# A change to a kernel

A Trainium2 kernel in Tile for eight cores. Each change is traced through the code before it is run; then its result is given, and at the end why.

## The inputs

From the reference program:

~~~python
kernel_name = 'mk_macaron_d1_jaxref_r8_9aa959'
~~~

The reference program's inputs, by name, type and shape, before any split over the cores:

~~~text
L0_attn_x: bfloat16 [8, 512, 128]
L0_attn_w_q: bfloat16 [128, 128]
L0_attn_w_k: bfloat16 [128, 32]
L0_attn_w_v: bfloat16 [128, 32]
L0_attn_w_o: bfloat16 [128, 128]
L0_ffn_ln1_w: bfloat16 [128]
L0_ffn_ln1_b: bfloat16 [128]
L0_ffn_w_qkv: bfloat16 [128, 384]
L0_ffn_w_proj: bfloat16 [128, 128]
L0_ffn_ln2_w: bfloat16 [128]
L0_ffn_ln2_b: bfloat16 [128]
L0_ffn_gate_w: bfloat16 [128, 8]
L0_ffn_gate_b: bfloat16 [8]
L0_ffn_w1: bfloat16 [8, 128, 512]
L0_ffn_w2: bfloat16 [8, 512, 128]
~~~

## The kernel

This version passes the check below.

~~~python
import numpy as np
from concourse import mybir, bass
from concourse.mybir import AluOpType as A, ActivationFunctionType as F
S, D, NT = 512, 128, 4
NE, HID = 8, 512
EPS = 1e-5
F32, F16, B16 = mybir.dt.float32, mybir.dt.float16, mybir.dt.bfloat16
SCALE = 1.0 / np.sqrt(8.0)
SHIFT = 50.0
RLO, RHI = 1e-30, 1e30
def input_shard_spec():
    return {"L0_attn_x": (("core_a", "core_b", "hbm"), None, None)}
def _consts():
    c = np.zeros((128, 132 + 1024), np.float32)
    c[:, :128] = np.eye(128)
    p = np.arange(128)
    for j in range(4):
        c[:, 128 + j] = (p % 32) // 8 == j
    pos = (4 * np.arange(128)[None, :] + np.arange(4)[:, None]).reshape(-1).astype(np.float64)
    inv = 1.0 / 10000.0 ** (np.arange(4) * 2.0 / 8)
    fr = pos[None, :] * inv[p % 4][:, None]
    c[:, 132:644] = np.cos(fr)
    c[:, 644:1156] = np.sin(fr)
    return c.astype(np.float16)
def kernel(tc, ins, outs):
    nc = tc.nc
    V, G, T, SC = nc.vector, nc.gpsimd, nc.tensor, nc.scalar
    PS = bass.MemoryType.PSUM
    ctab = nc.inline_tensor(_consts(), name="ctab")
    x_in = ins["L0_attn_x"]
    with tc.tile_pool(name="const", bufs=1) as cp, tc.tile_pool(name="work", bufs=3) as wp, \
         tc.tile_pool(name="pexp", bufs=24) as pp, tc.tile_pool(name="small", bufs=4) as sp, \
         tc.tile_pool(name="ps_s", bufs=3, space=PS) as pss, \
         tc.tile_pool(name="ps_m", bufs=1, space=PS) as psm:
        Q1, Q2 = nc.sync, nc.scalar
        xb = cp.tile([128, NT, D], B16, name="xb")
        Q1.dma_start(out=xb[:], in_=x_in[0].rearrange("(p t) d -> p t d", t=NT))
        cst = cp.tile([128, 132], F16, name="cst")
        Q2.dma_start(out=cst[:], in_=ctab[:, 0:132])
        wqkv = cp.tile([128, 384], B16, name="wqkv")
        Q2.dma_start(out=wqkv[:], in_=ins["L0_ffn_w_qkv"][:, :])
        def col(q, name):
            t = cp.tile([128, 1], B16, name=name + "_c")
            q.dma_start(out=t[:], in_=ins[name][:].rearrange("(p o) -> p o", o=1))
            return t
        ln1w, ln1b = col(Q1, "L0_ffn_ln1_w"), col(Q1, "L0_ffn_ln1_b")
        ln2w, ln2b = col(Q1, "L0_ffn_ln2_w"), col(Q1, "L0_ffn_ln2_b")
        wproj = cp.tile([128, D], B16, name="wproj")
        Q1.dma_start(out=wproj[:], in_=ins["L0_ffn_w_proj"][:, :])
        gw = cp.tile([128, NE], B16, name="gw")
        Q1.dma_start(out=gw[:], in_=ins["L0_ffn_gate_w"][:, :])
        gb = cp.tile([1, NE], B16, name="gb")
        Q1.dma_start(out=gb[:], in_=ins["L0_ffn_gate_b"][:].rearrange("(o e) -> o e", o=1))
        w1 = cp.tile([128, NE, HID], B16, name="w1")
        w2 = cp.tile([128, NE, 4, D], B16, name="w2")
        Q1.dma_start(out=w1[:], in_=ins["L0_ffn_w1"].rearrange("e d h -> d e h"))
        Q1.dma_start(out=w2[:], in_=ins["L0_ffn_w2"].rearrange("e (p c) d -> p e c d", c=4))
        awq = cp.tile([128, 128], B16, name="awq")
        awk = cp.tile([128, 32], B16, name="awk")
        awv = cp.tile([128, 32], B16, name="awv")
        awo = cp.tile([128, 128], B16, name="awo")
        rope = cp.tile([128, 1024], F16, name="rope")
        Q1.dma_start(out=awq[:], in_=ins["L0_attn_w_q"][:, :])
        Q1.dma_start(out=awk[:], in_=ins["L0_attn_w_k"][:, :])
        Q1.dma_start(out=awv[:], in_=ins["L0_attn_w_v"][:, :])
        Q1.dma_start(out=awo[:], in_=ins["L0_attn_w_o"][:, :])
        Q1.dma_start(out=rope[:], in_=ctab[:, 132:1156])
        ident = cst[:, 0:128]
        maskj = cst[:, 128:132]
        cosT, sinT = rope[:, 0:512], rope[:, 512:1024]
        neghalf = cp.tile([128, 2], F32, name="neghalf")
        V.memset(neghalf[:], -0.5)
        zero16 = cp.tile([128, 512], F16, name="zero16")
        V.memset(zero16[:], 0.0)
        iota8 = cp.tile([128, NE], F32, name="iota8")
        for e in range(NE):
            V.memset(iota8[:, e : e + 1], float(e))
        m2 = [psm.tile([128, 512], F32, name=f"m{k}") for k in range(2)]
        for w_ in range(14):
            T.matmul(m2[1][:], lhsT=zero16[:, 0:128], rhs=zero16[:], start=True, stop=True)
        ones1 = cp.tile([1, 128], F16, name="ones1")
        V.memset(ones1[:], 1.0)
        ln1w32 = cp.tile([128, 1], F32, name="ln1w32")
        V.tensor_copy(out=ln1w32[:], in_=ln1w[:])
        ln2w32 = cp.tile([128, 1], F32, name="ln2w32")
        G.tensor_copy(out=ln2w32[:], in_=ln2w[:])
        ln2b32 = cp.tile([128, 1], F32, name="ln2b32")
        G.tensor_copy(out=ln2b32[:], in_=ln2b[:])
        wf = cp.tile([128, 384], F16, name="wf")
        V.tensor_scalar(out=wf[:], in0=wqkv[:], scalar1=ln1w32[:], scalar2=None, op0=A.mult)
        bqp = m2[0][:]
        T.matmul(bqp[:, 0:1], lhsT=wqkv[:, 0:128], rhs=ln1b[:], start=True, stop=True)
        T.matmul(bqp[:, 128:256], lhsT=ln1b[:].to_broadcast([128, 128]), rhs=wqkv[:, 256:384], start=True, stop=True)
        bq = cp.tile([128, 1], F32, name="bq")
        V.tensor_copy(out=bq[:], in_=bqp[:, 0:1])
        bv = cp.tile([128, 128], F32, name="bv")
        V.tensor_copy(out=bv[:], in_=bqp[:, 128:256])
        ob = cp.tile([128, NT, D], B16, name="ob")
        rcs = cp.tile([128, 3, NT, 16], F32, name="rcs")
        wk_r = cp.tile([128, 4, 4, 8], B16, name="wk_r")
        wqs = cp.tile([128, 16, 2, 4], B16, name="wqs")
        wks = cp.tile([128, 4, 4, 2, 4], B16, name="wks")
        kv4 = awk[:].rearrange("p (g c) -> p g c", g=4)
        for j in range(4):
            G.tensor_copy(out=wk_r[:, :, j, :], in_=kv4)
        q4 = awq[:].rearrange("p (h u c) -> p h u c", h=16, u=2)
        G.tensor_scalar(out=wqs[:, :, 0, :], in0=q4[:, :, 1, :], scalar1=-1.0, scalar2=0.0, op0=A.mult, op1=A.add)
        G.tensor_copy(out=wqs[:, :, 1, :], in_=q4[:, :, 0, :])
        k4 = awk[:].rearrange("p (g u c) -> p g u c", g=4, u=2)
        for j in range(4):
            G.tensor_scalar(out=wks[:, :, j, 0, :], in0=k4[:, :, 1, :], scalar1=-1.0, scalar2=0.0, op0=A.mult, op1=A.add)
            G.tensor_copy(out=wks[:, :, j, 1, :], in_=k4[:, :, 0, :])
        wk_r2 = wk_r[:].rearrange("p g j c -> p (g j c)")
        wqs2 = wqs[:].rearrange("p h u c -> p (h u c)")
        wks2 = wks[:].rearrange("p g j u c -> p (g j u c)")
        class Att:
            pass
        atts = []
        for i in range(3):
            a = Att()
            a.q = cp.tile([128, NT, 128], F16, name=f"q{i}")
            a.k = cp.tile([128, 4, NT, 128], F16, name=f"k{i}")
            a.nv = 4 if i == 1 else 16
            a.vx = cp.tile([128, NT, a.nv + 2, 10], F16, name=f"v{i}")
            a.v = a.vx[:, :, 0 : a.nv]
            a.vf = a.vx[:].rearrange("p t h c -> p t (h c)")
            G.memset(a.vx[:].bitcast(F32)[:, :, :, 4:5], 0.0)
            G.memset(a.vx[:, :, a.nv :, 0:8], 0.0)
            G.memset(a.v[:, :, :, 8:9], 1.0)
            a.ffn = i != 1
            a.shift = SHIFT if a.ffn else 0.0
            a.res = {}
            a.idx = i
            atts.append(a)
        class Model:
            pe = act = dve = 0.0
            slots = [0.0, 0.0]
            sbuf = [0.0, 0.0, 0.0]
            acc = [0.0, 0.0, 0.0]
            next_ps = None
            cal = []
            steal = False
            suffix = ""
            cols = {4: 4000}
            light = False
            nsb = 0
        M = Model()
        INF = 1e9
        TICK, T0, WARM = 3.413, 16.4, 3060
        def warm():
            return M.cols.get(int((M.pe + T0) / TICK) - 1, 0) >= WARM
        def pe_add(cost, cols, k=1.62):
            f = 1.0 if warm() else k
            n = int((M.pe + T0) / TICK)
            M.cols[n] = M.cols.get(n, 0) + cols
            M.pe += cost * f
            return cost * f
        def ring():
            k = M.nsb % 3
            M.nsb += 1
            t_, M.sbuf[k] = M.sbuf[k], INF
            return ("s", k, pss.tile([128, 2, 4, 128], F32, tag="s", name="ps"), t_)
        def alloc():
            k = min(range(2), key=lambda j: M.slots[j])
            if M.slots[k] > M.pe + 0.03 and M.steal:
                sl = M.next_ps or (ring() if M.sbuf[M.nsb % 3] <= M.pe + 0.03 else None)
                if sl is not None:
                    M.next_ps = None
                    return sl
            M.slots[k] = INF
            return ("m", k)
        def release(sl, at):
            (M.slots if sl[0] == "m" else M.sbuf)[sl[1]] = at
        def book(base, dur):
            at = base
            M.cal = [c for c in M.cal if c[1] > M.pe - 1.0]
            if dur > 0.0:
                for b0, b1 in M.cal:
                    if at + dur <= b0:
                        break
                    at = max(at, b1)
                M.cal = sorted(M.cal + [(at, at + dur)])
            return at
        class Chain:
            def __init__(self, gen, key, ready, prio):
                self.gen, self.key, self.ready, self.prio = gen, key, ready, prio
                self.need, self.kind, self.npe, self.n = 0, "pe", 0.3, 0
        def stats(src, double, w, k, mvs):
            st = sp.tile([128, 6], F32, tag="st")
            V.bn_stats(out=st[:], in_=src)
            V.bn_aggr(out=mvs, in_=st[:])
            V.tensor_scalar(out=w[:, k : k + 1], in0=mvs[:, 1:2], scalar1=EPS, scalar2=None, op0=A.add)
            if double:
                V.tensor_scalar(out=w[:, k + 1 : k + 2], in0=mvs[:, 1:2], scalar1=1.0 + EPS, scalar2=EPS * EPS, op0=A.mult, op1=A.add)
        def rsqrt(src, double):
            n = 2 if double else 1
            mv = sp.tile([128, 2], F32, tag="mv")
            w = sp.tile([128, 2], F32, tag="w")
            stats(src, double, w, 0, mv)
            rs = sp.tile([128, 2], F32, tag="rs")
            G.tensor_tensor(out=rs[:, 0:n], in0=w[:, 0:n], in1=neghalf[:, 0:n], op=A.pow)
            return mv[:], rs[:]
        def norm(src, mv, rs, k):
            xh = wp.tile([128, 128], F16, tag="xh", bufs=5)
            V.tensor_scalar(out=xh[:], in0=src, scalar1=mv[:, 0:1], scalar2=rs[:, k : k + 1], op0=A.subtract, op1=A.mult)
            return xh
        def mt(k, n=None):
            ap = m2[k[1]][:] if k[0] == "m" else k[2][:, 0].rearrange("p j q -> p (j q)")
            return ap if n is None else ap[:, 0 : n * 128].rearrange("p (a q) -> p a q", a=n)
        def evac(out, src, dur, scale=None, bias=None):
            if M.steal:
                SC.activation(out=out, in_=src, func=F.Identity, scale=1.0 if scale is None else scale, bias=0.0 if bias is None else bias)
                M.act = max(M.act, M.pe + 0.3) + dur
                return 0.0
            if scale is None and bias is None:
                V.tensor_copy(out=out, in_=src)
            elif scale is None:
                V.tensor_scalar(out=out, in0=src, scalar1=bias, scalar2=None, op0=A.add)
            else:
                V.tensor_scalar(out=out, in0=src, scalar1=scale, scalar2=bias, op0=A.mult, op1=A.add)
            return dur
        def trans(xh, k):
            pt = mt(k).bitcast(F16)
            T.transpose(pt[:, 0:128], xh[:], ident)
            return pt
        def qkv(a, t, src, mv, rs, head):
            xh = norm(src, mv, rs, 1 if a.ffn else 0)
            av = None
            if a.ffn:
                av = wp.tile([128, 128], F32, tag="av", bufs=5)
                G.tensor_scalar(out=av[:], in0=src, scalar1=mv[:, 0:1], scalar2=rs[:, 0:1], op0=A.subtract, op1=A.mult)
            a.res[t] = (src, av)
            yield head[0], head[1], head[2], head[3], 1, "pe", 0.15
            sl = alloc()
            pt = trans(xh, sl)
            xT = wp.tile([128, 128], F16, tag="xT")
            d_ = evac(xT[:], pt[:, 0:128], 0.2)
            yield 0.1, d_, 0.55, [sl], 1, "pe", 0.25
            sl = alloc()
            pq = mt(sl, 4)
            mk = maskj.unsqueeze(2).to_broadcast([128, 4, 128])
            if a.ffn:
                T.matmul(pq[:, 1], lhsT=wf[:, 128:256], rhs=xT[:], start=True, stop=True)
                T.matmul(pq[:, 0], lhsT=wf[:, 0:128], rhs=xT[:], start=True, stop=True)
                T.matmul(pq[:, 2], lhsT=xT[:], rhs=wf[:, 256:384], start=True, stop=True)
                if t == 0 and a.idx == 0:
                    SC.activation(out=a.q[:, t], in_=pq[:, 0], func=F.Identity, bias=bq[:], scale=1.0)
                else:
                    evac(a.q[:, t], pq[:, 0], 0.25, bias=bq[:])
                V.tensor_tensor(out=a.k[:, :, t], in0=pq[:, 1:2].to_broadcast([128, 4, 128]), in1=mk, op=A.mult)
                V.tensor_tensor(out=a.v[:, t, :, 0:8], in0=pq[:, 2].rearrange("p (h c) -> p h c", h=16), in1=bv[:].rearrange("p (h c) -> p h c", h=16), op=A.add)
                yield 0.3, 1.05, 1.2, [sl], 0, "end", 0
            else:
                cs = cosT[:, t * 128 : t * 128 + 128]
                sn = sinT[:, t * 128 : t * 128 + 128]
                kr = wp.tile([128, 128], F16, tag="kr")
                for n_, w_ in enumerate((awq[:], wqs2, wk_r2, wks2)):
                    T.matmul(pq[:, n_], lhsT=w_, rhs=xT[:], start=True, stop=True)
                c1 = wp.tile([128, 2, 128], F32, tag="c1")
                c2 = wp.tile([128, 2, 128], F32, tag="c2")
                p4 = pq.rearrange("p (a b) q -> p a b q", b=2)
                V.tensor_tensor(out=c1[:], in0=p4[:, :, 0], in1=cs.unsqueeze(1).to_broadcast([128, 2, 128]), op=A.mult)
                V.tensor_tensor(out=c2[:], in0=p4[:, :, 1], in1=sn.unsqueeze(1).to_broadcast([128, 2, 128]), op=A.mult)
                V.tensor_tensor(out=kr[:], in0=c1[:, 1], in1=c2[:, 1], op=A.add)
                V.tensor_tensor(out=a.q[:, t], in0=c1[:, 0], in1=c2[:, 0], op=A.add)
                V.tensor_tensor(out=a.k[:, :, t], in0=kr[:].unsqueeze(1).to_broadcast([128, 4, 128]), in1=mk, op=A.mult)
                yield 0.4, 1.4, 0.3, [sl], 1, "pe", 0.1
                sl = alloc()
                pv_ = mt(sl)[:, 0:32].rearrange("p (h c) -> p h c", h=4)
                T.matmul(mt(sl)[:, 0:32], lhsT=xT[:], rhs=awv[:], start=True, stop=True)
                V.tensor_copy(out=a.v[:, t, :, 0:8], in_=pv_)
                yield 0.05, 0.1, 1.6, [sl], 0, "end", 0
        def scores(a, t, kt):
            sl = [M.next_ps or ring(), ring()]
            M.next_ps = None
            for j in range(4):
                for g in range(4):
                    T.matmul(sl[g // 2][2][:, g % 2, j], lhsT=a.k[32 * g : 32 * g + 32, j, kt], rhs=a.q[32 * g : 32 * g + 32, t], start=True, stop=True)
            return sl
        def expo(a, ps):
            pe = pp.tile([128, 2, 4, 128], B16, tag="pe")
            SC.activation(out=pe[:], in_=ps[:], func=F.Exp, bias=-a.shift, scale=SCALE)
            return pe
        def post(i, t):
            a = atts[i]
            src, av = a.res[t]
            sl = alloc()
            acc = mt(sl).rearrange("p (h c) -> p h c", h=16)
            for n_ in range(4):
                kt, pes, _ = done[i, t][n_]
                for h in range(16):
                    T.matmul(acc[:, h, 0:30], lhsT=pes[h // 8][:, (h // 4) % 2, h % 4], rhs=a.vf[:, kt, 10 * (h if a.ffn else h // 4) : 10 * (h if a.ffn else h // 4) + 30],
                             start=n_ == 0 and h == 0, stop=n_ == 3 and h == 15, skip_group_check=True)
                M.light = True
                if n_ < 3:
                    yield 0.27, 0.0, ("at", done[i, t][n_ + 1][2]), [], 0, "pe", 0.3
            rc = rcs[:, i, t]
            V.reciprocal(out=rc, in_=acc[:, :, 8])
            y16 = wp.tile([128, 128], F16, tag="y16")
            V.tensor_tensor(out=y16[:].rearrange("p (h c) -> p h c", h=16), in0=acc[:, :, 0:8],
                            in1=rc.unsqueeze(2).to_broadcast([128, 16, 8]), op=A.mult)
            yield 0.3, 0.4, 0.95, [sl], 1, "pe", 0.15
            sl = alloc()
            py = trans(y16, sl)
            yT = wp.tile([128, 128], F16, tag="yT")
            d_ = evac(yT[:], py[:, 0:128], 0.2)
            yield 0.1, d_, 0.55, [sl], 1, "pe", 0.15
            sl = alloc()
            z = mt(sl)
            T.matmul(z[:, 0:128], lhsT=yT[:], rhs=(wproj if a.ffn else awo)[:], start=True, stop=True)
            rn = cp.tile([128, 128], F32, name=f"rn{i}_{t}{M.suffix}")
            last = [0.1, 1.0, 2.6, [sl]]
            if a.ffn:
                f = wp.tile([128, 128], F32, tag="f")
                V.tensor_tensor(out=f[:], in0=z[:, 0:128], in1=av[:], op=A.add)
                mv, rs = rsqrt(f[:], False)
                xh = norm(f[:], mv, rs, 0)
                hf_ = wp.tile([128, 128], F32, tag="hf")
                G.tensor_scalar(out=hf_[:], in0=f[:], scalar1=0.5, scalar2=0.0, op0=A.mult, op1=A.add)
                base = wp.tile([128, 128], F32, tag="base", bufs=4)
                G.tensor_tensor(out=base[:], in0=hf_[:], in1=src, op=A.add)
                yield 0.1, 0.9, 2.5, [sl], 1, "pe", 0.15
                sl = alloc()
                pt = trans(xh, sl)
                xg = wp.tile([128, 1, 128], F16, tag="xg", bufs=4)
                d_ = evac(xg[:, 0], pt[:, 0:128], 0.25, scale=ln2w32[:], bias=ln2b32[:])
                yield 0.1, d_, 0.65, [sl], 1, "pe", 0.15
                sl = alloc()
                pg = mt(sl)
                T.matmul(pg[:, 0:8], lhsT=xg[:, 0], rhs=gw[:], start=True, stop=False)
                T.matmul(pg[:, 0:8], lhsT=ones1[:], rhs=gb[:], start=False, stop=True)
                mx = sp.tile([128, 8], F32, tag="mx")
                ix = sp.tile([128, 8], mybir.dt.uint32, tag="ix")
                V.max(out=mx[:], in_=pg[:, 0:8])
                V.max_index(out=ix[:], in_max=mx[:], in_values=pg[:, 0:8])
                oh = sp.tile([128, 8], F16, tag="oh")
                V.tensor_tensor(out=oh[:], in0=iota8[:], in1=ix[:, 0:1].to_broadcast([128, 8]), op=A.is_equal)
                oq = sp.tile([128, 8], F32, tag="oq")
                G.tensor_scalar(out=oq[:], in0=oh[:], scalar1=0.25, scalar2=0.0, op0=A.mult, op1=A.add)
                yield 0.1, 0.3, 1.0, [sl], 1, "pe", 0.3
                xe = wp.tile([128, NE, 128], F16, tag="xe")
                for hf in range(2):
                    sl = alloc()
                    pm = mt(sl, 4)
                    for e in range(4):
                        T.matmul(pm[:, e], lhsT=oh[:, 4 * hf + e : 4 * hf + e + 1].to_broadcast([128, 128]), rhs=ident, start=True, stop=True)
                    V.tensor_tensor(out=xe[:, 4 * hf : 4 * hf + 4], in0=pm, in1=xg[:].to_broadcast([128, 4, 128]), op=A.mult)
                    yield 0.3, 0.6, 0.2 if hf == 0 else 1.0, [sl], 1, "pe", 0.28 if hf == 0 else 0.27
                hs = wp.tile([128, 4, 128], F16, tag="hs")
                h2 = wp.tile([128, 4, 128], F16, tag="h2")
                for c2_ in range(2):
                    sl = alloc()
                    ph = mt(sl, 2)
                    for cc_ in range(2):
                        c = 2 * c2_ + cc_
                        for e in range(NE):
                            T.matmul(ph[:, cc_], lhsT=w1[:, e, c::4], rhs=xe[:, e], start=e == 0, stop=e == NE - 1)
                            if e == 3 or (e == 7 and cc_ == 0):
                                yield 0.27, 0.0, 0.0, [], 0, "pe", 0.27
                    hs_, h2_ = hs[:, 2 * c2_ : 2 * c2_ + 2], h2[:, 2 * c2_ : 2 * c2_ + 2]
                    d_ = evac(hs_, ph, 0.33)
                    release(sl, M.pe + 1.0)
                    V.tensor_tensor(out=h2_, in0=hs_, in1=hs_, op=A.mult)
                    G.tensor_scalar(out=h2_, in0=h2_, scalar1=0.044715, scalar2=1.0, op0=A.mult, op1=A.add)
                    G.tensor_tensor(out=h2_, in0=h2_, in1=hs_, op=A.mult)
                    if c2_ == 0:
                        yield 0.27, 0.2 + d_, 0.0, [], 1, "pe", 0.27
                yield 0.27, 0.2 + d_, 2.1, [], 0, "act", 0.52
                th = wp.tile([128, 512], F16, tag="th")
                SC.activation(out=th[:], in_=h2[:].rearrange("p c q -> p (c q)"), func=F.Tanh, scale=0.7978845608028654)
                gl = wp.tile([128, 4, 128], F16, tag="gl")
                V.scalar_tensor_tensor(out=gl[:].rearrange("p c q -> p (c q)"), in0=th[:], scalar=1.0, in1=hs[:].rearrange("p c q -> p (c q)"), op0=A.add, op1=A.mult)
                yield 0.52, 0.6, 0.95, [], 1, "pe", 0.27
                ym = wp.tile([128, NE, 128], F16, tag="ym")
                for hf in range(2):
                    sl = alloc()
                    py2 = mt(sl, 4)
                    for c in range(4):
                        T.matmul(py2, lhsT=gl[:, c], rhs=w2[:, 4 * hf : 4 * hf + 4, c, :], start=c == 0, stop=c == 3)
                        if c < 3:
                            yield 0.27, 0.0, 0.0, [], 0, "pe", 0.27
                    V.tensor_tensor(out=ym[:, 4 * hf : 4 * hf + 4], in0=py2, in1=oq[:, 4 * hf : 4 * hf + 4].unsqueeze(2).to_broadcast([128, 4, 128]), op=A.mult)
                    yield 0.27, 0.6, 0.0 if hf == 0 else 1.0, [sl], 1, "pe", 0.27 if hf == 0 else 0.55
                sl = alloc()
                for e in range(NE):
                    T.matmul(mt(sl)[:, 0:128], lhsT=ident, rhs=ym[:, e], start=e == 0, stop=e == NE - 1)
                V.tensor_tensor(out=rn[:] if i < 2 else ob[:, t], in0=mt(sl)[:, 0:128], in1=base[:], op=A.add)
                last = [0.55, 0.8, 2.4, [sl]]
            else:
                V.tensor_tensor(out=rn[:], in0=z[:, 0:128], in1=src, op=A.add)
            if i < 2:
                mv, rs = rsqrt(rn[:], atts[i + 1].ffn)
                yield from qkv(atts[i + 1], t, rn[:], mv, rs, last)
            else:
                yield last[0], last[1], last[2], last[3], 0, "end", 0
        mask32 = cp.tile([128, 4], F32, name="mask32")
        V.tensor_copy(out=mask32[:], in_=maskj)
        rdy = {}
        chains = []
        todo = {i: [(t, kt) for t in range(4) for kt in range(4)] for i in range(3)}
        done = {(i, t): [] for i in range(3) for t in range(4)}
        every = [cp.tile([128, 8, D], B16, name=f"every{t}") for t in range(NT)]
        coll = []
        checked = []
        def opened(co, dst):
            if not co:
                cm = tc.collective(replica_groups=[list(range(8))], shared_outs=[e_[:] for e_ in dst], sems=len(dst))
                co.extend([cm, cm.__enter__()])
        def send(t):
            cc = coll[1]
            inc = cc.remote_dma_broadcast_einops(every[t][:], ob[:, t], remote_sem=cc.sems[t], repeat="R p f -> S p R f")
            cc.wait_inc(cc.sems[t], inc, acquire=[every[t][:]])
            nc.sync.dma_start(out=outs[0].rearrange("r (p t) d -> p r t d", t=NT)[:, :, t], in_=every[t][:])
        def run(ch):
            kind = ch.kind
            ready = ch.ready
            ch.n += 1
            try:
                cost, dve, lat, rel, need, nkind, npe = next(ch.gen)
            except StopIteration:
                chains.remove(ch)
                return
            if kind == "act":
                st = max(M.act, ready)
                M.act = st + cost
                base = M.act + 0.2
            else:
                pe_add(cost, 480 if M.light else cost * 1900)
                M.light = False
                base = M.pe + 0.25
            d0 = book(base, dve)
            M.dve = d0 + dve
            for s_ in rel:
                release(s_, d0 + dve + 0.15)
            ch.ready = max(M.pe, lat[1]) if isinstance(lat, tuple) else d0 + lat - 0.25
            ch.need, ch.kind, ch.npe = need, nkind, npe
            if nkind == "end":
                rdy[ch.key] = ch.ready
                chains.remove(ch)
                for _ in ch.gen:
                    pass
                if ch.key[0] == 3:
                    send(ch.key[1])
        ones32 = cp.tile([128, 1], F16, name="ones32")
        V.memset(ones32[:], 1.0)
        flag = cp.tile([1, 1], mybir.dt.int32, name="flag")
        fmine = cp.tile([128, 2], B16, name="fmine")
        fall = cp.tile([128, 8, 2], B16, name="fall")
        def guard():
            n = 3 * NT * 16
            r2 = rcs[:].rearrange("p i t h -> p (i t h)")
            lo = wp.tile([128, n], F16, tag="lo")
            cnt = sp.tile([128, 1], F32, tag="cnt")
            c16 = sp.tile([128, 1], F16, tag="c16")
            V.tensor_scalar(out=lo[:], in0=r2, scalar1=RLO, scalar2=None, op0=A.is_ge)
            V.scalar_tensor_tensor(out=lo[:], in0=r2, scalar=RHI, in1=lo[:], op0=A.is_le, op1=A.mult)
            V.reduce_sum(out=cnt[:], in_=lo[:], axis=mybir.AxisListType.X)
            V.tensor_copy(out=c16[:], in_=cnt[:])
            yield 0.0, 1.0, 1.0, [], 1, "pe", 0.05
            sl = alloc()
            T.matmul(mt(sl)[:, 0:1], lhsT=c16[:].to_broadcast([128, 128]), rhs=ones32[:], start=True, stop=True)
            V.tensor_scalar(out=fmine[:], in0=mt(sl)[:, 0:1].to_broadcast([128, 2]), scalar1=float(128 * n) - 0.5, scalar2=None, op0=A.is_lt)
            yield 0.03, 0.1, 0.5, [sl], 0, "end", 0
            opened(coll, every + [fall])
            cc = coll[1]
            inc = cc.remote_dma_broadcast_einops(fall[:], fmine[:], remote_sem=cc.sems[NT], repeat="R p f -> S p R f")
            cc.wait_inc(cc.sems[NT], inc, acquire=[fall[:]])
            V.reduce_max(out=flag[:], in_=fall[0:1].rearrange("p r f -> p (r f)"), axis=mybir.AxisListType.X)
        def exact():
            M.steal, M.suffix = False, "x"
            M.slots = [0.0, 0.0]
            M.next_ps = None
            def drain(gen):
                for y_ in gen:
                    for s_ in y_[3]:
                        release(s_, 0.0)
            for t in range(NT):
                drain(qkv(atts[0], t, xb[:, t], mv4[:, t], rs4[:, t], (0.0, 0.0, 0.0, [])))
            for i in range(3):
                a = atts[i]
                for t in range(NT):
                    pes = [[pp.tile([128, 2, 4, 128], B16, tag="pe", name="pe") for _ in range(2)] for _ in range(NT)]
                    for h in range(16):
                        g, j = h // 4, h % 4
                        T.matmul(m2[0][:], lhsT=a.q[32 * g : 32 * g + 32, t], rhs=a.k[32 * g : 32 * g + 32, j], start=True, stop=True)
                        mx = sp.tile([128, 1], F32, tag="rmax")
                        V.reduce_max(out=mx[:], in_=m2[0][:], axis=mybir.AxisListType.X)
                        nm = sp.tile([128, 1], F32, tag="nmax")
                        V.tensor_scalar(out=nm[:], in0=mx[:], scalar1=-SCALE, scalar2=None, op0=A.mult)
                        ex = wp.tile([128, 512], F16, tag="ex")
                        SC.activation(out=ex[:], in_=m2[0][:], func=F.Exp, bias=nm[:], scale=SCALE)
                        pt = m2[1][:].bitcast(F16)
                        for kt in range(NT):
                            T.transpose(pt[:, kt * 128 : kt * 128 + 128], ex[:, kt * 128 : kt * 128 + 128], ident)
                        for kt in range(NT):
                            V.tensor_copy(out=pes[kt][h // 8][:, g % 2, j], in_=pt[:, kt * 128 : kt * 128 + 128])
                    done[i, t] = [(kt, pes[kt], 0.0) for kt in range(NT)]
                    drain(post(i, t))
        def run_act(limit):
            for ch in sorted(chains, key=lambda c: c.ready):
                if ch.kind == "act" and ch.ready <= limit:
                    run(ch)
        def filler(gap):
            n = int(min(gap, 4.0) / (0.14 if warm() else 0.215))
            if M.next_ps is None and M.sbuf[M.nsb % 3] <= M.pe:
                M.next_ps = ring()
            if M.next_ps is not None:
                dst = M.next_ps[2][:, 0, 0:2].rearrange("p j q -> p (j q)")
            else:
                k = min(range(2), key=lambda j: M.slots[j])
                if M.slots[k] > M.pe:
                    return
                dst = m2[k][:, 0:256]
            for _ in range(n):
                T.matmul(dst, lhsT=zero16[:, 0:128], rhs=zero16[:, 0:256], start=True, stop=True)
                pe_add(0.14, 256, 1.55)
        with tc.manual_schedule(engines={mybir.EngineType.PE, mybir.EngineType.Activation}):
            mv4 = cp.tile([128, NT, 2], F32, name="mv4")
            w4 = cp.tile([128, NT, 2], F32, name="w4")
            rs4 = cp.tile([128, NT, 2], F32, name="rs4")
            for t in range(NT):
                stats(xb[:, t], True, w4[:, t], 0, mv4[:, t])
            G.tensor_tensor(out=rs4[:], in0=w4[:], in1=neghalf[:, 0:1].unsqueeze(2).to_broadcast([128, NT, 2]), op=A.pow)
            for t in range(NT):
                ch = Chain(qkv(atts[0], t, xb[:, t], mv4[:, t], rs4[:, t], (0.0, 0.23, 0.6, [])), (0, t), 0.0, t)
                chains.append(ch)
                run(ch)
            while chains or any(todo.values()):
                if not checked and not any(todo.values()) and all(c.key[0] == 3 and c.n >= 4 for c in chains):
                    checked.append(1)
                    ch = Chain(guard(), (9, 0), 0.0, -1)
                    chains.append(ch)
                    run(ch)
                now = M.pe
                sc_t = INF
                best = None
                if True:
                    for i in range(3):
                        for n, (t, kt) in enumerate(todo[i]):
                            if (i, t) in rdy and (i, kt) in rdy:
                                tt = max(rdy[i, t], rdy[i, kt])
                                key = (max(tt - now, 0.0), i, t, kt)
                                if best is None or key < best[0]:
                                    best = (key, i, t, kt, tt)
                    if best is not None:
                        sc_t = max(best[4], M.sbuf[M.nsb % 3], 0.0 if M.next_ps else M.sbuf[(M.nsb + 1) % 3])
                if sc_t <= now + 0.02:
                    _, i, t, kt, _ = best
                    todo[i].remove((t, kt))
                    pss_ = scores(atts[i], t, kt)
                    pe_add(0.38, 512, 1.45)
                    pes = []
                    for _, sk, ps, _ in pss_:
                        st = max(M.act, M.pe + 0.25)
                        run_act(st + 0.05)
                        st = max(M.act, M.pe + 0.25)
                        pes.append(expo(atts[i], ps))
                        M.act = st + 0.904
                        M.sbuf[sk] = M.act + 0.2
                    done[i, t].append((kt, pes, M.act + 0.2))
                    if len(done[i, t]) == 4:
                        ch = Chain(post(i, t), (i + 1, t), done[i, t][0][2], i * 4 + t)
                        ch.need, ch.npe = 1, 0.3
                        chains.append(ch)
                    continue
                run_act(now)
                hit = False
                M.steal = (best is None or best[4] > now + 1.2) and M.act < now + 0.6
                nxt = sc_t
                for ch in sorted(chains, key=lambda c: (c.key[0] == 3, -c.key[1] if c.key[0] == 3 and not any(todo.values()) else c.prio)):
                    if ch.kind != "pe":
                        nxt = min(nxt, max(ch.ready, now + 0.05))
                        continue
                    fr = min(M.slots) if ch.need else 0.0
                    if M.steal and ch.need:
                        fr = 0.0 if M.next_ps else min(fr, M.sbuf[M.nsb % 3])
                    r = max(ch.ready, fr)
                    if r <= now + 0.02 and (now + ch.npe <= sc_t + 0.35):
                        run(ch)
                        hit = True
                        break
                    nxt = min(nxt, max(r, now + 0.05))
                if hit:
                    continue
                if nxt - now > 0.15:
                    filler(nxt - now)
                M.pe = max(nxt, now + 0.02, M.pe)
        coll[0].__exit__(None, None, None)
        bad = nc.values_load(flag[0:1, 0:1], min_val=0, max_val=1)
        with tc.If(bad != 0):
            exact()
            coll.clear()
            opened(coll, every)
            for t in range(NT):
                send(t)
            coll[0].__exit__(None, None, None)
~~~

## The check

Each version is built for the chip and then run in the instruction-level simulator with its race detector on. The run must end, and the outputs must be finite and agree with the reference within bounds. A version can fail by a data race, a semaphore race, a deadlock, NaN or inf, wrong values, a read of memory that it has not written, or a refusal by the build. The simulator fills memory that was never written with NaN and refuses most reads of bytes that still belong to an earlier tile. Tile gives a tile its slot at its first write; tiles of one tag take their slots in the order in which the code first writes them, while other ready work may be reordered; a deadlock over slots is found when the kernel is built.

## Change 1, to the kernel above

~~~diff
--- before.py
+++ after.py
@@ -28,7 +28,7 @@
     PS = bass.MemoryType.PSUM
     ctab = nc.inline_tensor(_consts(), name="ctab")
     x_in = ins["L0_attn_x"]
-    with tc.tile_pool(name="const", bufs=1) as cp, tc.tile_pool(name="work", bufs=3) as wp, \
+    with tc.tile_pool(name="const", bufs=1) as cp, tc.tile_pool(name="work", bufs=4) as wp, \
          tc.tile_pool(name="pexp", bufs=24) as pp, tc.tile_pool(name="small", bufs=4) as sp, \
          tc.tile_pool(name="ps_s", bufs=3, space=PS) as pss, \
          tc.tile_pool(name="ps_m", bufs=1, space=PS) as psm:
@@ -68,8 +68,6 @@
         ident = cst[:, 0:128]
         maskj = cst[:, 128:132]
         cosT, sinT = rope[:, 0:512], rope[:, 512:1024]
-        neghalf = cp.tile([128, 2], F32, name="neghalf")
-        V.memset(neghalf[:], -0.5)
         zero16 = cp.tile([128, 512], F16, name="zero16")
         V.memset(zero16[:], 0.0)
         iota8 = cp.tile([128, NE], F32, name="iota8")
@@ -87,7 +85,7 @@
         ln2b32 = cp.tile([128, 1], F32, name="ln2b32")
         G.tensor_copy(out=ln2b32[:], in_=ln2b[:])
         wf = cp.tile([128, 384], F16, name="wf")
-        V.tensor_scalar(out=wf[:], in0=wqkv[:], scalar1=ln1w32[:], scalar2=None, op0=A.mult)
+        V.tensor_scalar(out=wf[:], in0=wqkv[:], scalar1=ln1w32[:], scalar2=float((1.0 + EPS) ** -0.5), op0=A.mult, op1=A.mult)
         bqp = m2[0][:]
         T.matmul(bqp[:, 0:1], lhsT=wqkv[:, 0:128], rhs=ln1b[:], start=True, stop=True)
         T.matmul(bqp[:, 128:256], lhsT=ln1b[:].to_broadcast([128, 128]), rhs=wqkv[:, 256:384], start=True, stop=True)
@@ -141,6 +139,7 @@
             cal = []
             steal = False
             suffix = ""
+            live = True
             cols = {4: 4000}
             light = False
             nsb = 0
@@ -185,21 +184,18 @@
             def __init__(self, gen, key, ready, prio):
                 self.gen, self.key, self.ready, self.prio = gen, key, ready, prio
                 self.need, self.kind, self.npe, self.n = 0, "pe", 0.3, 0
-        def stats(src, double, w, k, mvs):
+        def rsqrt(src, double):
+            mv = sp.tile([128, 2], F32, tag="mv")
             st = sp.tile([128, 6], F32, tag="st")
             V.bn_stats(out=st[:], in_=src)
-            V.bn_aggr(out=mvs, in_=st[:])
-            V.tensor_scalar(out=w[:, k : k + 1], in0=mvs[:, 1:2], scalar1=EPS, scalar2=None, op0=A.add)
+            V.bn_aggr(out=mv[:], in_=st[:])
+            rs = sp.tile([128, 2], F32, tag="rs")
+            inv_std(rs, mv[:, 1:2], double)
+            return mv[:], rs[:]
+        def inv_std(rs, var, double):
             if double:
-                V.tensor_scalar(out=w[:, k + 1 : k + 2], in0=mvs[:, 1:2], scalar1=1.0 + EPS, scalar2=EPS * EPS, op0=A.mult, op1=A.add)
-        def rsqrt(src, double):
-            n = 2 if double else 1
-            mv = sp.tile([128, 2], F32, tag="mv")
-            w = sp.tile([128, 2], F32, tag="w")
-            stats(src, double, w, 0, mv)
-            rs = sp.tile([128, 2], F32, tag="rs")
-            G.tensor_tensor(out=rs[:, 0:n], in0=w[:, 0:n], in1=neghalf[:, 0:n], op=A.pow)
-            return mv[:], rs[:]
+                G.tensor_scalar(out=rs[:, 1:2], in0=var, scalar1=EPS * EPS / (1.0 + EPS), scalar2=-0.5, op0=A.add, op1=A.pow)
+            G.tensor_scalar(out=rs[:, 0:1], in0=var, scalar1=EPS, scalar2=-0.5, op0=A.add, op1=A.pow)
         def norm(src, mv, rs, k):
             xh = wp.tile([128, 128], F16, tag="xh", bufs=5)
             V.tensor_scalar(out=xh[:], in0=src, scalar1=mv[:, 0:1], scalar2=rs[:, k : k + 1], op0=A.subtract, op1=A.mult)
@@ -309,7 +305,7 @@
             z = mt(sl)
             T.matmul(z[:, 0:128], lhsT=yT[:], rhs=(wproj if a.ffn else awo)[:], start=True, stop=True)
             rn = cp.tile([128, 128], F32, name=f"rn{i}_{t}{M.suffix}")
-            last = [0.1, 1.0, 2.6, [sl]]
+            last = [0.1, 0.8, 2.4, [sl]]
             if a.ffn:
                 f = wp.tile([128, 128], F32, tag="f")
                 V.tensor_tensor(out=f[:], in0=z[:, 0:128], in1=av[:], op=A.add)
@@ -319,7 +315,7 @@
                 G.tensor_scalar(out=hf_[:], in0=f[:], scalar1=0.5, scalar2=0.0, op0=A.mult, op1=A.add)
                 base = wp.tile([128, 128], F32, tag="base", bufs=4)
                 G.tensor_tensor(out=base[:], in0=hf_[:], in1=src, op=A.add)
-                yield 0.1, 0.9, 2.5, [sl], 1, "pe", 0.15
+                yield 0.1, 0.75, 2.3, [sl], 1, "pe", 0.15
                 sl = alloc()
                 pt = trans(xh, sl)
                 xg = wp.tile([128, 1, 128], F16, tag="xg", bufs=4)
@@ -345,32 +341,43 @@
                     for e in range(4):
                         T.matmul(pm[:, e], lhsT=oh[:, 4 * hf + e : 4 * hf + e + 1].to_broadcast([128, 128]), rhs=ident, start=True, stop=True)
                     V.tensor_tensor(out=xe[:, 4 * hf : 4 * hf + 4], in0=pm, in1=xg[:].to_broadcast([128, 4, 128]), op=A.mult)
-                    yield 0.3, 0.6, 0.2 if hf == 0 else 1.0, [sl], 1, "pe", 0.28 if hf == 0 else 0.27
+                    yield 0.3, 0.6, 0.2 if hf == 0 else 0.35, [sl], 1, "pe", 0.28 if hf == 0 else 0.27
                 hs = wp.tile([128, 4, 128], F16, tag="hs")
                 h2 = wp.tile([128, 4, 128], F16, tag="h2")
+                th = wp.tile([128, 4, 128], F16, tag="th")
+                gl = wp.tile([128, 4, 128], F16, tag="gl")
+                def act_half(hs=hs, h2=h2, th=th, gl=gl):
+                    SC.activation(out=th[:, 0:2], in_=h2[:, 0:2], func=F.Tanh, scale=0.7978845608028654 * 0.044715)
+                    V.scalar_tensor_tensor(out=gl[:, 0:2], in0=th[:, 0:2], scalar=1.0, in1=hs[:, 0:2], op0=A.add, op1=A.mult)
+                    yield 0.31, 0.33, 0.7, [], 0, "end", 0
                 for c2_ in range(2):
                     sl = alloc()
                     ph = mt(sl, 2)
-                    for cc_ in range(2):
-                        c = 2 * c2_ + cc_
-                        for e in range(NE):
-                            T.matmul(ph[:, cc_], lhsT=w1[:, e, c::4], rhs=xe[:, e], start=e == 0, stop=e == NE - 1)
-                            if e == 3 or (e == 7 and cc_ == 0):
-                                yield 0.27, 0.0, 0.0, [], 0, "pe", 0.27
+                    for g_ in range(2):
+                        for cc_ in range(2):
+                            c = 2 * c2_ + cc_
+                            for e in range(4 * g_, 4 * g_ + 4):
+                                T.matmul(ph[:, cc_], lhsT=w1[:, e, c::4], rhs=xe[:, e], start=e == 0 and cc_ == 0, stop=e == NE - 1, skip_group_check=True)
+                            if not (g_ == 1 and cc_ == 1):
+                                yield 0.27, 0.0, 0.2 if c2_ == 0 and g_ == 0 and cc_ == 1 else 0.0, [], 0, "pe", 0.27
                     hs_, h2_ = hs[:, 2 * c2_ : 2 * c2_ + 2], h2[:, 2 * c2_ : 2 * c2_ + 2]
                     d_ = evac(hs_, ph, 0.33)
                     release(sl, M.pe + 1.0)
                     V.tensor_tensor(out=h2_, in0=hs_, in1=hs_, op=A.mult)
-                    G.tensor_scalar(out=h2_, in0=h2_, scalar1=0.044715, scalar2=1.0, op0=A.mult, op1=A.add)
-                    G.tensor_tensor(out=h2_, in0=h2_, in1=hs_, op=A.mult)
+                    V.scalar_tensor_tensor(out=h2_, in0=h2_, scalar=1.0 / 0.044715, in1=hs_, op0=A.add, op1=A.mult)
                     if c2_ == 0:
-                        yield 0.27, 0.2 + d_, 0.0, [], 1, "pe", 0.27
-                yield 0.27, 0.2 + d_, 2.1, [], 0, "act", 0.52
-                th = wp.tile([128, 512], F16, tag="th")
-                SC.activation(out=th[:], in_=h2[:].rearrange("p c q -> p (c q)"), func=F.Tanh, scale=0.7978845608028654)
-                gl = wp.tile([128, 4, 128], F16, tag="gl")
-                V.scalar_tensor_tensor(out=gl[:].rearrange("p c q -> p (c q)"), in0=th[:], scalar=1.0, in1=hs[:].rearrange("p c q -> p (c q)"), op0=A.add, op1=A.mult)
-                yield 0.52, 0.6, 0.95, [], 1, "pe", 0.27
+                        if M.live:
+                            ch = Chain(act_half(), ("g", i, t), M.pe + 1.6, i * 4 + t)
+                            ch.kind = "act"
+                            chains.append(ch)
+                        else:
+                            for _ in act_half():
+                                pass
+                        yield 0.27, 0.6 + d_, 0.0, [], 1, "pe", 0.27
+                yield 0.27, 0.6 + d_, 1.5, [], 0, "act", 0.31
+                SC.activation(out=th[:, 2:4], in_=h2[:, 2:4], func=F.Tanh, scale=0.7978845608028654 * 0.044715)
+                V.scalar_tensor_tensor(out=gl[:, 2:4], in0=th[:, 2:4], scalar=1.0, in1=hs[:, 2:4], op0=A.add, op1=A.mult)
+                yield 0.31, 0.33, 0.7, [], 1, "pe", 0.27
                 ym = wp.tile([128, NE, 128], F16, tag="ym")
                 for hf in range(2):
                     sl = alloc()
@@ -380,12 +387,14 @@
                         if c < 3:
                             yield 0.27, 0.0, 0.0, [], 0, "pe", 0.27
                     V.tensor_tensor(out=ym[:, 4 * hf : 4 * hf + 4], in0=py2, in1=oq[:, 4 * hf : 4 * hf + 4].unsqueeze(2).to_broadcast([128, 4, 128]), op=A.mult)
-                    yield 0.27, 0.6, 0.0 if hf == 0 else 1.0, [sl], 1, "pe", 0.27 if hf == 0 else 0.55
+                    yield 0.27, 0.6, 0.0, [sl], 1, "pe", 0.27
                 sl = alloc()
                 for e in range(NE):
                     T.matmul(mt(sl)[:, 0:128], lhsT=ident, rhs=ym[:, e], start=e == 0, stop=e == NE - 1)
+                    if e == 3:
+                        yield 0.27, 0.0, 0.5, [], 0, "pe", 0.27
                 V.tensor_tensor(out=rn[:] if i < 2 else ob[:, t], in0=mt(sl)[:, 0:128], in1=base[:], op=A.add)
-                last = [0.55, 0.8, 2.4, [sl]]
+                last = [0.27, 0.6, 2.3, [sl]]
             else:
                 V.tensor_tensor(out=rn[:], in0=z[:, 0:128], in1=src, op=A.add)
             if i < 2:
@@ -467,7 +476,7 @@
             cc.wait_inc(cc.sems[NT], inc, acquire=[fall[:]])
             V.reduce_max(out=flag[:], in_=fall[0:1].rearrange("p r f -> p (r f)"), axis=mybir.AxisListType.X)
         def exact():
-            M.steal, M.suffix = False, "x"
+            M.steal, M.suffix, M.live = False, "x", False
             M.slots = [0.0, 0.0]
             M.next_ps = None
             def drain(gen):
@@ -516,17 +525,20 @@
                 pe_add(0.14, 256, 1.55)
         with tc.manual_schedule(engines={mybir.EngineType.PE, mybir.EngineType.Activation}):
             mv4 = cp.tile([128, NT, 2], F32, name="mv4")
-            w4 = cp.tile([128, NT, 2], F32, name="w4")
             rs4 = cp.tile([128, NT, 2], F32, name="rs4")
+            st4 = cp.tile([128, NT, 6], F32, name="st4")
             for t in range(NT):
-                stats(xb[:, t], True, w4[:, t], 0, mv4[:, t])
-            G.tensor_tensor(out=rs4[:], in0=w4[:], in1=neghalf[:, 0:1].unsqueeze(2).to_broadcast([128, NT, 2]), op=A.pow)
+                V.bn_stats(out=st4[:, t], in_=xb[:, t])
+            for t in range(NT):
+                V.bn_aggr(out=mv4[:, t], in_=st4[:, t])
+            G.tensor_scalar(out=rs4[:, :, 1], in0=mv4[:, :, 1], scalar1=EPS * EPS / (1.0 + EPS), scalar2=-0.5, op0=A.add, op1=A.pow)
+            G.tensor_scalar(out=rs4[:, :, 0], in0=mv4[:, :, 1], scalar1=EPS, scalar2=-0.5, op0=A.add, op1=A.pow)
             for t in range(NT):
                 ch = Chain(qkv(atts[0], t, xb[:, t], mv4[:, t], rs4[:, t], (0.0, 0.23, 0.6, [])), (0, t), 0.0, t)
                 chains.append(ch)
                 run(ch)
             while chains or any(todo.values()):
-                if not checked and not any(todo.values()) and all(c.key[0] == 3 and c.n >= 4 for c in chains):
+                if not checked and not any(todo.values()) and all(c.key[0] == "g" or c.key[0] == 3 and c.n >= 4 for c in chains):
                     checked.append(1)
                     ch = Chain(guard(), (9, 0), 0.0, -1)
                     chains.append(ch)
~~~

### Trace

1. Hunks in order.
 - `work` pool: `bufs=3` becomes 4.
 - `neghalf` is removed.
 - `wf` gains a constant factor `(1.0 + EPS) ** -0.5`.
 - `M.live` is added.
 - `stats` is gone; `rsqrt` and the new `inv_std` use `G.tensor_scalar` with add, then pow.
 - Modelled costs and latencies shrink in `post`.
 - `th`, `gl` become [128,4,128], written in halves. `act_half` becomes its own chain with key `("g", i, t)`.
 - The `w1` matmuls are regrouped, with `start` only once per bank.
 - The cubic of the gelu is rewritten on V.
 - The last expert sum gains a yield after `e == 3`.
 - `exact` sets `M.live` False.
 - The prologue uses `st4`, `mv4`, `rs4` and drops `w4`. The guard condition admits "g" keys.

2. Removed names. `neghalf` was read in the old `rsqrt` and in the `rs4` line; both are replaced. `stats` was called in the old `rsqrt` and in the prologue, and `w4` was used in the prologue alone; these uses are gone too. `exact` reads `mv4[:, t]` and `rs4[:, t]`, both still written in the prologue. No dangling read remains.

3. Space. The default-depth `wp` tags hold, in bytes per partition: xT 256, kr 256, c1 1024, c2 1024, y16 256, yT 256, f 512, hf 512, xe 2048, hs 1024, h2 1024, th 1024, gl 1024, ym 2048, lo 384, ex 1024. That is 13,696, so four copies take about 54 KiB. `pexp` takes 24 x 2048 = 48 KiB. The const pool is dominated by w1 and w2 (16 KiB), k (12 KiB), the 24 rn names (12 KiB) and every (8 KiB), some 66 KiB in all. The sum is near 175 KiB, against the 208 KiB the Trainium skill's SBUF page gives as usable. It fits.

4. Double norm. The old column 1 was (var(1+EPS)+EPS²)^-0.5. The new one is (var+EPS²/(1+EPS))^-0.5, and the missing (1+EPS)^-0.5 is in `wf`. Does every reader of column 1 pass through `wf`? `norm(src, mv, rs, 1 if a.ffn else 0)` feeds `xT`, and the ffn branch multiplies q, k and v all by `wf`. `av` uses column 0, and the biases come from `wqkv`. The algebra holds.
 With `double` False only column 0 of `rs` is written. Its readers are `norm(f[:], mv, rs, 0)` and the non-ffn qkv, both column 0. No unwritten byte is read.

5. Operands. `G.tensor_scalar` reads SBUF `mv` and writes SBUF `rs`, both fp32, so GpSimd touches no PSUM. Pow already ran on that engine in a tensor_tensor; whether the two-op scalar form accepts it the Trainium skill does not say, and no printed line refuses it. `rs4[:, :, 1]` and `mv4[:, :, 1]` both have shape [128,4]. Each partition is handled by the same core, so no cross-core reading arises.

6. The `w1` accumulation. `ph = mt(sl, 2)` is 256 fp32 columns of one bank. The order is cc0 e0-3, cc1 e0-3, cc0 e4-7, cc1 e4-7, with `start=e == 0 and cc_ == 0`. Does cc1's e0 add to stale data? The PSUM page of the Trainium skill says a first_mm matmul clears the bits of the whole bank in the written quadrants, and a later write without it overwrites where the bit is clear. At cc1 e0 the bits of columns 128-255 are clear, so it overwrites; e1-e7 add. cc0's e4 finds its bits set and adds. A second `start` in between would have broken cc0, and none is issued.
 Can another chain write this bank during the yields? `alloc` sets the slot to INF and, for a stolen bank, `ring` sets `sbuf[k]` to INF. The only release is after `evac`. `filler` takes `next_ps` or a slot not above `M.pe`, so it avoids the bank. Closed.

7. Expert sum. The added yield at `e == 3` has `rel` empty and need 0, so `sl` stays held. Only e==0 starts. The matmuls continue in the same columns, and TensorE completes matmuls in program order.

8. `act_half` order: can the `w2` matmuls reading `gl[:, 0]` be emitted before it runs? The chain is created at PE time P with ready = P+1.6. The main chain then adds 0.27 for this step and 0.27 for each of four more steps, so `M.pe` is at least P+1.35. Its "act" yield gives base at least P+1.6 and ready = d0+1.5-0.25, at least P+2.85. Colder clocks only increase this. Both are "act" kind, run only by `run_act`, which sorts by `ready` and takes all up to `limit`. Whenever the second half is admitted, the first is admitted before it. Only after the second half does the chain become "pe" and read `gl`. Thus `gl[:, 0:2]` is always emitted first.
 In `exact`, `M.live` is False and `act_half` is consumed inline. Its default arguments bind the right tiles.

9. Scheduler bookkeeping. `chains.append(ch)` inside a generator is safe: the callers iterate sorted copies. Sort keys stay (bool, number), since `"g" == 3` is False and prio is numeric. At "end", `rdy[("g", i, t)]` is inert and `send` is skipped. The guard condition tolerates "g" before comparing `c.n`.

10. Slots. Can `hs`, `h2`, `th`, `gl`, `xe` or `ym` wait in a cycle on the manually ordered PE and ACT queues? A layer 2 post needs scores over all four kt, hence all four layer 0 posts and layer 1 posts traced to their end. At most four ffn chains are open in a layer, and four slots exist. The fifth `th` therefore waits only for work already emitted. `oq` and `oh` have four, and `base` and `xg` have four as before. No cycle.

11. Gelu. The new h2 is (hs²+1/0.044715)·hs. Tanh's scale carries 0.044715, so the argument equals 0.798·(hs+0.044715·hs³). In fp16 it would overflow only for hs near 40; normalized inputs and a one-hot expert scale make that remote. Its relative rounding is no worse than in the old form. `V.scalar_tensor_tensor` in place on `h2_` has matching element-by-element patterns, all starting at partition 0.

12. Collective opening. `send` uses `coll[1]`, filled by `guard` once all scores are issued and every post(2, t) has `n >= 4`. Could post(2,0) now finish first, since latencies fell by roughly 2-3 in model time? The sort puts key 3 chains last, and each still has more than twenty steps after n = 4. Leftover layer 2 scores cost about 1.8 of ACT time each, so the exact margin depends on the simulated schedule, which cannot be formed by hand. It remains a risk of an index error at build, not a demonstrated one.
 The reciprocal is emitted in the fourth run, so `n >= 4` still implies that `rcs` is written before guard reads it.

13. Weighing. The riskiest new access is the read of `gl[:, 0:2]` written by a separate chain; it closes by `M.pe + 1.6` against the main chain's later ready time together with `sorted(chains, key=lambda c: c.ready)`. The bank sharing closes by the single `start`. What remains open is the collective's opening time and acceptance of pow as a second scalar operation; neither is shown to fail. The forecast is that the version passes.

Verdict before the run: it passes the check (chance of passing: 77 in 100).

### Result

The version was refused by the build.

~~~text
AssertionError: tensor_scalar on nc.gpsimd: op0=add and op1=pow must each be one of bypass, add, subtract, mult, max, min, is_equal, is_gt, is_ge, is_le, is_lt, the Pool engine's TENSOR_SCALAR op set (neuron-cc: NCC_IXCG966 "Instruction engine check failed (Pool)"; a bit-vector op pair is a Vector-engine-only form there, NCC_IBIR766). not_equal and the bit-vector ops run on nc.vector.tensor_scalar; divide, pow, mod and abs_max on neither engine's tensor_scalar
~~~

## Trying a fix

The message says that `tensor_scalar` on `nc.gpsimd` got `op0=add` and `op1=pow`, and that `pow` is on neither engine's `tensor_scalar`. Step 5 left exactly this form open. In code order the first such call is the prologue's `G.tensor_scalar` into `rs4[:, :, 1]`; the `rs4[:, :, 0]` line and both lines of `inv_std` carry the same pair. All four came with change 1, which replaced a Pool `tensor_tensor` with `op=A.pow` that the passing kernel built. Moving them to `V` would meet the same refusal. A repair can supply an add in an accepted form, then that `tensor_tensor`, whose exponent operand is `neghalf`. The offsets `EPS` and `EPS * EPS / (1.0 + EPS)` stay, the latter because `wf` now carries the remaining factor.

~~~diff
--- before.py
+++ after.py
@@ -69,4 +69,6 @@
         maskj = cst[:, 128:132]
         cosT, sinT = rope[:, 0:512], rope[:, 512:1024]
+        neghalf = cp.tile([128, 2], F32, name="neghalf")
+        V.memset(neghalf[:], -0.5)
         zero16 = cp.tile([128, 512], F16, name="zero16")
         V.memset(zero16[:], 0.0)
@@ -194,7 +196,10 @@
             return mv[:], rs[:]
         def inv_std(rs, var, double):
+            n = 2 if double else 1
+            w = sp.tile([128, 2], F32, tag="w")
+            V.tensor_scalar(out=w[:, 0:1], in0=var, scalar1=EPS, scalar2=None, op0=A.add)
             if double:
-                G.tensor_scalar(out=rs[:, 1:2], in0=var, scalar1=EPS * EPS / (1.0 + EPS), scalar2=-0.5, op0=A.add, op1=A.pow)
-            G.tensor_scalar(out=rs[:, 0:1], in0=var, scalar1=EPS, scalar2=-0.5, op0=A.add, op1=A.pow)
+                V.tensor_scalar(out=w[:, 1:2], in0=var, scalar1=EPS * EPS / (1.0 + EPS), scalar2=None, op0=A.add)
+            G.tensor_tensor(out=rs[:, 0:n], in0=w[:, 0:n], in1=neghalf[:, 0:n], op=A.pow)
         def norm(src, mv, rs, k):
             xh = wp.tile([128, 128], F16, tag="xh", bufs=5)
@@ -532,6 +537,8 @@
             for t in range(NT):
                 V.bn_aggr(out=mv4[:, t], in_=st4[:, t])
-            G.tensor_scalar(out=rs4[:, :, 1], in0=mv4[:, :, 1], scalar1=EPS * EPS / (1.0 + EPS), scalar2=-0.5, op0=A.add, op1=A.pow)
-            G.tensor_scalar(out=rs4[:, :, 0], in0=mv4[:, :, 1], scalar1=EPS, scalar2=-0.5, op0=A.add, op1=A.pow)
+            w4 = cp.tile([128, NT, 2], F32, name="w4")
+            V.tensor_scalar(out=w4[:, :, 1], in0=mv4[:, :, 1], scalar1=EPS * EPS / (1.0 + EPS), scalar2=None, op0=A.add)
+            V.tensor_scalar(out=w4[:, :, 0], in0=mv4[:, :, 1], scalar1=EPS, scalar2=None, op0=A.add)
+            G.tensor_tensor(out=rs4[:], in0=w4[:], in1=neghalf[:, 0:1].unsqueeze(2).to_broadcast([128, NT, 2]), op=A.pow)
             for t in range(NT):
                 ch = Chain(qkv(atts[0], t, xb[:, t], mv4[:, t], rs4[:, t], (0.0, 0.23, 0.6, [])), (0, t), 0.0, t)
~~~

No `tensor_scalar` with `pow` remains, and both power calls have the form that the passing kernel built. Every column of `w` and `w4` that is read is written first, and the new tiles take well under 1 KiB per partition. The factor in `wf` still matches the column 1 offset. The build stopped in the prologue, so a later fault may be hidden: the timing of `coll`, the split gelu or the regrouped `w1` sums. The trace found no failure there. Chance of passing: 85 in 100.

The patched version passed the check.

The run confirms the patched version for the check, although it was not run on a chip. The patch cures the fault at all four calls while keeping the column 1 offset and the factor in `wf`. It gives up only the fused add and pow, since the adds on `V` and the tiles `neghalf`, `w` and `w4` return. The split gelu, the regrouped `w1` sums and the opening of `coll` passed in this version's schedule, but no run tested any of them alone.

## Why change 1 failed

The deciding rule comes from the message: the scalar form on GpSimd takes each of its two operations from a fixed set without pow, and the Vector engine's scalar form has no pow either. Before the change, the power went through `G.tensor_tensor`, with the exponent read from `neghalf`. That instruction form protected these lines; that they ran on GpSimd was not enough by itself. The refusal concerns the form of the call; no value, order or memory space was at fault.

On a chip. The build refuses this version, so no program exists and nothing reaches a chip.

The trace in hindsight. Step 5 went wrong. It saw the pair of add and pow, found that "no printed line refuses it", and moved on: the absence of a refusal closed the step. Step 13 named it again as open and still forecast a pass. The printed code offered a clue. The kernel kept a `neghalf` tile and separate `w` and `w4` tiles to run pow as a tensor_tensor, and its `G.tensor_scalar` calls used only mult, add or subtract. That made the new form untested, though only the message gives the list.

Step 1 is wrong in two details that do not bear on the fault. `gl` already had the shape [128,4,128], and not every modelled cost shrinks: the Vector cost of the `h2` steps rises from `0.2 + d_` to `0.6 + d_`.

Step 4 holds: the patched version keeps its offset and the factor in `wf`, and the outputs agreed with the reference.

Step 12 left the collective's opening as a risk. The patched version keeps the new guard condition and all the changed costs and latencies, and it passed, so the risk did not show there. Step 3's sum is approximate, and the patched version keeps `bufs=4` and was built.

To carry over. When a change moves an operation such as pow from `tensor_tensor` to `tensor_scalar`, check that the instruction form on that engine accepts the operation; its use in another form on the same engine proves nothing.
